# A change to a kernel

A Trainium2 kernel in Tile for eight cores. Each change is traced through the code before it is run; then its result is given, and at the end why.

## The inputs

From the reference program:

~~~python
kernel_name = 'mk_seq_postln_d1_jaxref_r4_69a562'
_drawn_inputs = setup_float32
def setup_float32(seed: int=0):
    np.random.seed(seed)
    _w = jnp.asarray
    def _L0_attn_setup():
        import jax, jax.numpy as jnp
        import numpy as np
        B, L, D = (2, 512, 256)
        H, HD = (16, 64)
        LD = 64
        key = jax.random.key(0)
        ks = jax.random.split(key, 6)
        s = lambda fan_in: 1.0 / np.sqrt(fan_in)
        x_bld = jax.random.normal(ks[0], (B, L, D), dtype=jnp.float32)
        Wq = jax.random.normal(ks[1], (D, H, HD), dtype=jnp.float32) * s(D)
        Wkv_down = jax.random.normal(ks[2], (D, LD), dtype=jnp.float32) * s(D)
        Wk_up = jax.random.normal(ks[3], (LD, H, HD), dtype=jnp.float32) * s(LD)
        Wv_up = jax.random.normal(ks[4], (LD, H, HD), dtype=jnp.float32) * s(LD)
        Wout = jax.random.normal(ks[5], (H, HD, D), dtype=jnp.float32) * s(H * HD)
        return {'x_bld': x_bld, 'Wq': Wq, 'Wkv_down': Wkv_down, 'Wk_up': Wk_up, 'Wv_up': Wv_up, 'Wout': Wout}
    _L0_attn_in = _L0_attn_setup()
    def _L0_ffn_setup():
        import math
        import jax, jax.numpy as jnp
        import numpy as np
        CAPACITY_FACTOR = 1.25
        key = jax.random.key(0)
        ks = jax.random.split(key, 5)
        B, S, H, F, E = (4, 1024, 256, 256, 32)
        scale_in = 1.0 / math.sqrt(H)
        scale_mid = 1.0 / math.sqrt(F)
        return {'x': jax.random.normal(ks[0], (B, S, H), dtype=jnp.float32), 'w_router': jax.random.normal(ks[1], (H, E), dtype=jnp.float32) * scale_in, 'w_gate': jax.random.normal(ks[2], (E, H, F), dtype=jnp.float32) * scale_in, 'w_up': jax.random.normal(ks[3], (E, H, F), dtype=jnp.float32) * scale_in, 'w_down': jax.random.normal(ks[4], (E, F, H), dtype=jnp.float32) * scale_mid}
    _L0_ffn_in = _L0_ffn_setup()
    _d = {'L0_attn_x_bld': _L0_attn_in['x_bld'], 'L0_attn_Wq': _L0_attn_in['Wq'], 'L0_attn_Wkv_down': _L0_attn_in['Wkv_down'], 'L0_attn_Wk_up': _L0_attn_in['Wk_up'], 'L0_attn_Wv_up': _L0_attn_in['Wv_up'], 'L0_attn_Wout': _L0_attn_in['Wout'], 'L0_ffn_w_router': _L0_ffn_in['w_router'], 'L0_ffn_w_gate': _L0_ffn_in['w_gate'], 'L0_ffn_w_up': _L0_ffn_in['w_up'], 'L0_ffn_w_down': _L0_ffn_in['w_down']}
    _x0 = _d['L0_attn_x_bld']
    _d['L0_attn_x_bld'] = jax.random.normal(jax.random.fold_in(jax.random.key(0), 1), (8, 1024, 256), dtype=_x0.dtype)
    del _x0
    return _d
def setup_float32(seed=0):
    import zlib
    import numpy as np
    out = dict(_drawn_inputs(seed))
    spreads = {}
    factors = {}
    for name, (base, spread) in spreads.items():
        noise = np.random.default_rng([zlib.crc32(name.encode()), seed]).standard_normal(out[name].shape)
        drawn = base * np.exp(spread * noise) if base else spread * noise
        out[name] = jnp.asarray(drawn.astype(out[name].dtype))
    for name, factor in factors.items():
        out[name] = (out[name] * factor).astype(out[name].dtype)
    return out
def setup_inputs():
    return {k: jnp.asarray(v).astype(jnp.bfloat16) for k, v in setup_float32(0).items()}
~~~

## The kernel

This version passes the check below.

~~~python
from collections import deque
import numpy as np
import concourse.bass as bass
import concourse.tile as tile
from concourse.libnrt import get_dma_mask_from_physical, logical_to_physical_core_id
from concourse.replica_groups import CoreAddress
from concourse import mybir
BF = mybir.dt.bfloat16
F16 = mybir.dt.float16
F32 = mybir.dt.float32
I32 = mybir.dt.int32
U32 = mybir.dt.uint32
ACT = mybir.ActivationFunctionType
ALU = mybir.AluOpType
AX = mybir.AxisListType
L, D, H, LD, E, F = 1024, 256, 16, 64, 32, 256
NP = H // 2
CAP = 320
S = 32
NJ = E * S // 128
EPS = 1e-5
GROUPS = [(0, 3), (3, 3), (6, 2)]
ALLC = [list(range(8))]
def input_shard_spec():
    return {"L0_attn_x_bld": (("core_a", "core_b", "hbm"), None, None)}
def kernel(tc, ins, outs):
    nc = tc.nc
    x = ins["L0_attn_x_bld"]
    Wq, Wkvd, Wku, Wvu, Wo = (ins["L0_attn_" + n] for n in ("Wq", "Wkv_down", "Wk_up", "Wv_up", "Wout"))
    Wr, Wg, Wu, Wd = (ins["L0_ffn_w_" + n] for n in ("router", "gate", "up", "down"))
    out = outs[0]
    with (
        tc.sbuf_pool(name="const", bufs=1) as cp,
        tc.sbuf_pool(name="work", bufs=2) as wp,
        tc.sbuf_pool(name="pp", bufs=10) as pp,
        tc.tile_pool(name="dram", bufs=1, space=bass.MemoryType.DRAM) as dp,
        tc.tile_pool(name="ps_s", bufs=5, space=bass.MemoryType.PSUM) as ps_s,
        tc.tile_pool(name="ps_y", bufs=1, space=bass.MemoryType.PSUM) as ps_y,
        tc.tile_pool(name="ps_m", bufs=2, space=bass.MemoryType.PSUM) as ps_m,
    ):
        xv = x[0].rearrange("(t p) d -> p t d", p=128)
        xt = [cp.tile([128, n, D], BF, name=f"xt{g}") for g, (_, n) in enumerate(GROUPS)]
        wqv = Wq.rearrange("(k p) h e -> p k (h e)", p=128)
        wqa = cp.tile([128, 2, 128], BF, name="wqa")
        wqb = cp.tile([128, 2, 384], BF, name="wqb")
        wqc = cp.tile([128, 2, 512], BF, name="wqc")
        wku = cp.tile([64, H * LD], BF, name="wku")
        wkv1 = cp.tile([128, 2, 64], BF, name="wkv1")
        wvu = cp.tile([64, H * LD], BF, name="wvu")
        wo = cp.tile([128, NP, D], BF, name="wo", tag="r")
        wr = cp.tile([128, 2, E], BF, name="wr")
        nc.sync.dma_start(xt[0][:], xv[:, 0:3, :])
        nc.scalar.dma_start(wqa[:], wqv[:, :, 0:128])
        nc.scalar.dma_start(wku[:], Wku.rearrange("c h e -> c (h e)"))
        nc.sync.dma_start(wkv1[:], Wkvd.rearrange("(k p) c -> p k c", p=128))
        nc.sync.dma_start(xt[1][:], xv[:, 3:6, :])
        nc.scalar.dma_start(wqb[:], wqv[:, :, 128:512])
        nc.sync.dma_start(xt[2][:], xv[:, 6:8, :])
        nc.sync.dma_start(wqc[:], wqv[:, :, 512:1024])
        nc.sync.dma_start(wvu[:], Wvu.rearrange("c h e -> c (h e)"))
        nc.sync.dma_start(wo[:], Wo.rearrange("(a b) e o -> (b e) a o", b=2))
        nc.sync.dma_start(wr[:], Wr.rearrange("(k p) e -> p k e", p=128))
        def wqs(p, k):
            if p == 0:
                return wqa[:, k, :]
            if p < 4:
                return wqb[:, k, (p - 1) * 128 : p * 128]
            return wqc[:, k, (p - 4) * 128 : (p - 3) * 128]
        ident = cp.tile([128, 128], BF, name="ident")
        nc.gpsimd.memset(ident[:], 0.0)
        nc.gpsimd.affine_select(ident[:], ident[:], [[-1, 128]], ALU.not_equal, 1.0, base=0, channel_multiplier=1)
        bd = cp.tile([128, NP, 128], BF, name="bd", tag="bd")
        nc.gpsimd.memset(bd[:], 0.0)
        wvT = cp.tile([128, NP, 128], BF, name="wvT")
        nc.gpsimd.memset(wvT[:], 0.0)
        tri = cp.tile([128, 128], BF, name="tri")
        nc.gpsimd.memset(tri[:], 1.0)
        nc.gpsimd.affine_select(tri[:], tri[:], [[1, 128]], ALU.is_gt, 0.0, base=0, channel_multiplier=-1)
        ones = cp.tile([128, 128], BF, name="ones")
        nc.gpsimd.memset(ones[:], 1.0)
        iot = cp.tile([128, E * S], F16, name="iot")
        nc.gpsimd.iota(iot[:], [[1, E * S]], base=0, channel_multiplier=0, allow_small_or_imprecise_dtypes=True)
        iof = cp.tile([128, E], F32, name="iof")
        nc.gpsimd.iota(iof[:], [[1, E]], base=0, channel_multiplier=0, allow_small_or_imprecise_dtypes=True)
        one0 = cp.tile([16, 128], F32, name="one0")
        nc.gpsimd.memset(one0[:], 0.0)
        nc.gpsimd.memset(one0[0:1, :], 1.0)
        zt = cp.tile([128, 1, D], BF, name="zt")
        nc.gpsimd.memset(zt[:], 0.0)
        wgu = cp.tile([128, E, 2, 2 * F], BF, name="wgu")
        wd = cp.tile([128, E, 2, D], BF, name="wd")
        xs = [dp.tile([E * S, D], BF, name=f"xs{g}") for g in range(2)]
        ys = [dp.tile([E * S, D], BF, name=f"ys{g}") for g in range(2)]
        for c in range(0, E, 4):
            nc.sync.dma_start(wgu[:, c : c + 4, :, 0:F], Wg[c : c + 4].rearrange("e (k p) f -> p e k f", p=128))
            nc.sync.dma_start(wgu[:, c : c + 4, :, F : 2 * F], Wu[c : c + 4].rearrange("e (k p) f -> p e k f", p=128))
            nc.sync.dma_start(wd[:, c : c + 4], Wd[c : c + 4].rearrange("e (k p) f -> p e k f", p=128))
            if c in (4, 8):
                nc.sync.dma_start(xs[c // 4 - 1][:].rearrange("(a p) d -> p a d", p=128), zt[:].broadcast_to([128, NJ, D]))
        pid = nc.sync.partition_id()
        below = nc.inline_tensor(np.tril(np.ones((8, 8), np.float32), -1), name="below_tab")
        rmask = cp.tile([16, 8], F32, name="rmask")
        nc.sync.dma_start(rmask[:], below[bass.ds(pid, 1), :].broadcast_to([16, 8]))
        load = {"a": 0.0, "v": 0.0}
        def vcopy(o, i):
            nc.vector.tensor_copy(o, i)
        def acopy(o, i):
            nc.scalar.activation(o, i, ACT.Copy)
        def evac(o, i):
            cols = int(np.prod(i.shape[1:]))
            a, v = cols / 1.2 + 51, cols / 0.96 + 65
            if load["a"] + a < load["v"] + v:
                load["a"] += a
                acopy(o, i)
            else:
                load["v"] += v
                vcopy(o, i)
        wkvd = cp.tile([128, 2, 128], BF, name="wkvd")
        xT = [cp.tile([128, 2, n * 128], BF, name=f"xT{g}") for g, (_, n) in enumerate(GROUPS)]
        latT = [cp.tile([128, n * 128], BF, name=f"latT{g}") for g, (_, n) in enumerate(GROUPS)]
        lat = [cp.tile([128, n, LD + 1], BF, name=f"lat{g}") for g, (_, n) in enumerate(GROUPS)]
        tile_of = {}
        for g, (t0, n) in enumerate(GROUPS):
            for t in range(n):
                tile_of[t0 + t] = (g, t)
        def prep_x(g, cpy):
            n = GROUPS[g][1]
            pt = ps_m.tile([128, 2, n * 128], BF, name="pxt", tag="m")
            for t in range(n):
                for k in range(2):
                    nc.tensor.transpose(pt[:, k, t * 128 : t * 128 + 128], xt[g][:, t, k * 128 : k * 128 + 128], ident[:])
            cpy(xT[g][:], pt[:])
        def prep_lat(g, cpy):
            n = GROUPS[g][1]
            pl = ps_m.tile([128, n * 128], F32, name="pl", tag="m")
            for k in range(2):
                nc.tensor.matmul(pl[:], wkvd[:, k, :], xT[g][:, k, :], start=k == 0, stop=k == 1)
            cpy(latT[g][:], pl[:])
            nc.vector.memset(lat[g][:, :, LD : LD + 1], 1.0)
            pn = ps_m.tile([128, n, LD], F32, name="pn", tag="m")
            for t in range(n):
                for k in range(2):
                    nc.tensor.matmul(pn[:, t, :], xT[g][:, k, t * 128 : t * 128 + 128], wkvd[:, k, 0:LD], start=k == 0, stop=k == 1)
            vcopy(lat[g][:, :, 0:LD], pn[:])
        wqT = cp.tile([128, NP, 256], BF, name="wqT", tag="wqT")
        wqf = [cp.tile([128, 2, 128], BF, name=f"wqf{p}") for p in range(NP)]
        def blockdiag(dst, src):
            pv = ps_m.tile([128, NP, 64], BF, name="pv", tag="m")
            for p in range(NP):
                nc.tensor.transpose(pv[:, p, :], src[:, p * 128 : p * 128 + 128], ident[0:64, 0:64])
            vcopy(dst[0:64, :, 0:64], pv[0:64])
            vcopy(dst[64:128, :, 64:128], pv[64:128])
        def fold_t(p0, p1, cpy):
            pq = ps_m.tile([128, p1 - p0, 256], BF, name="pq", tag="m")
            for p in range(p0, p1):
                for k in range(2):
                    nc.tensor.transpose(pq[:, p - p0, k * 128 : k * 128 + 128], wqs(p, k), ident[:])
            cpy(wqT[:, p0:p1, :], pq[:])
        def fold_q(p, cpy):
            pw = ps_m.tile([128, 2, 128], F32, name="pw", tag="m")
            for k in range(2):
                nc.tensor.matmul(pw[:, k, :], wqT[:, p, k * 128 : k * 128 + 128], bd[:, p, :], start=True, stop=True)
            cpy(wqf[p][:], pw[:])
        w2 = cp.tile([128, NP, D], BF, name="w2")
        def fold_out(p):
            pw = ps_m.tile([128, 2, D], F32, name="pw2", tag="m")
            for j in range(2):
                nc.tensor.matmul(pw[:, j, :], wvT[:, p + j, :], wo[:, p + j, :], start=True, stop=True)
            vcopy(w2[:, p : p + 2, :], pw[:])
        qTs = {}
        def proj(g, p):
            W = GROUPS[g][1] * 128
            pq = ps_m.tile([128, W], F32, name="pqp", tag="m")
            for k in range(2):
                nc.tensor.matmul(pq[:], wqf[p][:, k, :], xT[g][:, k, :], start=k == 0, stop=k == 1)
            qT = wp.tile([128, W], BF, name="qT", tag="qT", bufs=4)
            evac(qT[:], pq[:])
            qTs[g, p] = qT
        yns = [cp.tile([128, n, H * LD], BF, name=f"yn{g}", tag=f"yn{g % 2}") for g, (_, n) in enumerate(GROUPS)]
        rcs = cp.tile([128, len(GROUPS), NP, 6], F32, name="rcs")
        pys = {}
        def score(batch):
            tiles = []
            for segs in batch:
                ss = [ps_s.tile([128, 512], F32, name="s", tag="s") for _ in range(2)]
                for g, p, kt, q0, nq, o in segs:
                    kg, kk = tile_of[kt]
                    for h in range(2):
                        nc.tensor.matmul(
                            ss[h][:, o * 128 : (o + nq) * 128],
                            latT[kg][64 * h : 64 * h + 64, kk * 128 : kk * 128 + 128],
                            qTs[g, p][64 * h : 64 * h + 64, q0 * 128 : (q0 + nq) * 128],
                            start=True,
                            stop=True,
                        )
                tiles.append(ss)
            res = []
            for segs, ss in zip(batch, tiles):
                w = (segs[-1][5] + segs[-1][4]) * 128
                pts = []
                for h in range(2):
                    pt = pp.tile([128, 512], BF, name="pt", tag="p")
                    load["a"] += w / 1.2 + 51
                    nc.scalar.activation(pt[:, 0:w], ss[h][:, 0:w], ACT.Exp, scale=0.125)
                    dg = [o for g, p, kt, q0, nq, o in segs if kt == GROUPS[g][0] + q0]
                    while dg:
                        m = 1
                        while m < len(dg) and dg[m] == dg[0] + m:
                            m += 1
                        v = pt[:, dg[0] * 128 : (dg[0] + m) * 128].rearrange("p (m q) -> p m q", m=m)
                        nc.gpsimd.affine_select(v, v, [[0, m], [1, 128]], ALU.is_ge, 0.0, base=0, channel_multiplier=-1)
                        dg = dg[m:]
                    pts.append(pt)
                res.append((segs, pts))
            return res
        def pv_parts(batch):
            parts = []
            for segs, pts in batch:
                for sg in segs:
                    if not parts or parts[-1][0] != sg[:2]:
                        parts.append((sg[:2], []))
                    parts[-1][1].append((sg, pts))
            return parts
        def pv(part):
            (g, p), items = part
            t0, n = GROUPS[g]
            first = (g, p) not in pys
            if first:
                pys[g, p] = ps_y.tile([128, n, 2, LD + 1], F32, name="py", tag="y")
            py = pys[g, p]
            for (_, _, kt, q0, nq, o), pts in items:
                kg, kk = tile_of[kt]
                for h in range(2):
                    for qt in range(q0, q0 + nq):
                        nc.tensor.matmul(
                            py[:, qt, h, :],
                            pts[h][:, (o + qt - q0) * 128 : (o + qt - q0 + 1) * 128],
                            lat[kg][:, kk, :],
                            start=first,
                            stop=kt == max(0, t0 + qt - 1),
                            skip_group_check=True,
                        )
                        first = False
            sg = items[-1][0]
            if (g, p, sg[2], sg[3] + sg[4] - 1) in lastb:
                rc = rcs[:, g, p, 0 : 2 * n].rearrange("p (q h o) -> p q h o", h=2, o=1)
                with tc.high_priority():
                    nc.vector.reciprocal(rc, py[:, :, :, LD : LD + 1])
                    nc.vector.tensor_tensor(
                        yns[g][:, :, p * 128 : p * 128 + 128].rearrange("p q (h c) -> p q h c", h=2),
                        py[:, :, :, 0:LD],
                        rc.broadcast_to([128, n, 2, LD]),
                        ALU.mult,
                    )
                load["v"] += 102 + n * 128 / 0.96 + 70
                return p == NP - 1
            return False
        def rsqrt(var, n, tag):
            ve = wp.tile([128, n], F32, name="ve", tag=tag + "ve")
            nc.vector.tensor_scalar(ve[:], var, EPS, None, ALU.add)
            ti = wp.tile([128, n], I32, name="ti", tag=tag + "ti")
            nc.vector.tensor_scalar(ti[:], ve[:].bitcast(I32), 1, None, ALU.arith_shift_right)
            y = wp.tile([128, n], F32, name="y", tag=tag + "y")
            nc.vector.tensor_scalar(y[:].bitcast(I32), ti[:], -1.0, float(0x5F3759DF), ALU.mult, ALU.add)
            for _ in range(2):
                a = wp.tile([128, n], F32, name="a", tag=tag + "a")
                nc.vector.tensor_tensor(a[:], y[:], y[:], ALU.mult)
                nc.vector.scalar_tensor_tensor(a[:], a[:], -0.5, ve[:], ALU.mult, ALU.mult)
                y2 = wp.tile([128, n], F32, name="y2", tag=tag + "y")
                nc.vector.scalar_tensor_tensor(y2[:], a[:], 1.5, y[:], ALU.add, ALU.mult)
                y = y2
            return y
        def layernorm(r, n, o, tag):
            st = wp.tile([128, n, 6], F32, name="st", tag=tag + "st")
            mv = wp.tile([128, n, 2], F32, name="mv", tag=tag + "mv")
            for t in range(n):
                nc.vector.bn_stats(st[:, t, :], r[:, t, :])
                nc.vector.bn_aggr(mv[:, t, :], st[:, t, :])
            rs = rsqrt(mv[:, :, 1], n, tag)
            for t in range(n):
                nc.vector.tensor_scalar(o[:, t, :], r[:, t, :], mv[:, t, 0:1], rs[:, t : t + 1], ALU.subtract, ALU.mult)
        st_ = {}
        state = {"hold": 0, "tail": False}
        def post(g, tail):
            t0, n = GROUPS[g]
            c1 = acopy if tail else evac
            r = cp.tile([128, n, D], F32, name=f"r{g}", tag="r")
            for t in range(n):
                pyt = ps_m.tile([128, NP, 128], BF, name="pyt", tag="m")
                for p in range(NP):
                    nc.tensor.transpose(pyt[:, p, :], yns[g][:, t, p * 128 : p * 128 + 128], ident[:])
                yT = wp.tile([128, NP, 128], BF, name="yT", tag="yT")
                c1(yT[:], pyt[:])
                yield 520
                po = ps_m.tile([128, D], F32, name="po", tag="m")
                for p in range(NP):
                    nc.tensor.matmul(po[:], yT[:, p, :], w2[:, p, :], start=p == 0, stop=p == NP - 1)
                nc.vector.tensor_tensor(r[:, t, :], po[:], xt[g][:, t, :], ALU.add)
                yield 1050
            x1 = cp.tile([128, n, D], BF, name=f"x1{g}")
            layernorm(r, n, x1, "l1")
            yield -4
            x1T = cp.tile([128, 2, n * 128], BF, name=f"x1T{g}", tag="x1T")
            px = ps_m.tile([128, 2, n * 128], BF, name="px", tag="m")
            for t in range(n):
                for k in range(2):
                    nc.tensor.transpose(px[:, k, t * 128 : t * 128 + 128], x1[:, t, k * 128 : k * 128 + 128], ident[:])
            c1(x1T[:], px[:])
            yield 390
            pl = ps_m.tile([128, n, E], F32, name="plg", tag="m")
            for t in range(n):
                for k in range(2):
                    nc.tensor.matmul(pl[:, t, :], x1T[:, k, t * 128 : t * 128 + 128], wr[:, k, :], start=k == 0, stop=k == 1)
            lg = wp.tile([128, n, E], F32, name="lg", tag="lg")
            vcopy(lg[:], pl[:])
            mx = wp.tile([128, n, 8], F32, name="mx", tag="mx")
            ix = wp.tile([128, n, 8], U32, name="ix", tag="ix")
            for t in range(n):
                nc.vector.max(mx[:, t, :], lg[:, t, :])
                nc.vector.max_index(ix[:, t, :], mx[:, t, :], lg[:, t, :])
            ixf = wp.tile([128, n, 1], F32, name="ixf", tag="ixf")
            vcopy(ixf[:], ix[:, :, 0:1])
            oh = cp.tile([128, n, E], BF, name=f"oh{g}")
            nc.vector.tensor_tensor(
                oh[:], iof[:].unsqueeze(1).broadcast_to([128, n, E]), ixf[:].broadcast_to([128, n, E]), ALU.is_equal
            )
            yield -3
            pr = ps_m.tile([128, n + 1, E], F32, name="pr", tag="m")
            for t in range(n):
                for u in range(t):
                    nc.tensor.matmul(pr[:, t, :], ones[:], oh[:, u, :], start=u == 0, stop=False)
                nc.tensor.matmul(pr[:, t, :], tri[:], oh[:, t, :], start=t == 0, stop=True)
            for t in range(n):
                nc.tensor.matmul(pr[:, n, :], ones[:], oh[:, t, :], start=t == 0, stop=t == n - 1)
            cnt = cp.tile([128, E], F32, name=f"cnt{g}")
            vcopy(cnt[:], pr[:, n, :])
            tmp = wp.tile([128, n, E], F32, name="tmp", tag="tmp")
            nc.vector.tensor_tensor(tmp[:], pr[:, 0:n, :], oh[:], ALU.mult)
            rk = cp.tile([128, n, 1], F32, name=f"rk{g}")
            nc.vector.tensor_reduce(rk[:], tmp[:], AX.X, ALU.add)
            big = wp.tile([128, n, 1], F32, name="big", tag="big")
            nc.vector.tensor_scalar(big[:], rk[:], float(S), 1.0e6, ALU.is_ge, ALU.mult)
            nc.vector.tensor_tensor(big[:], big[:], rk[:], ALU.add)
            slf = cp.tile([128, n, 1], F32, name=f"slf{g}")
            nc.vector.scalar_tensor_tensor(slf[:], ixf[:], float(S), big[:], ALU.mult, ALU.add)
            lm = wp.tile([128, n, E], F32, name="lm", tag="lm")
            nc.vector.tensor_tensor(lm[:], lg[:], mx[:, :, 0:1].broadcast_to([128, n, E]), ALU.subtract)
            le = wp.tile([128, n, E], F32, name="le", tag="le")
            nc.scalar.activation(le[:], lm[:], ACT.Exp)
            st_[g] = dict(x1=x1, oh=oh, cnt=cnt, rk=rk, slf=slf, le=le)
        def gate(g):
            n = GROUPS[g][1]
            gs = wp.tile([128, n, 1], F32, name="gs", tag="gs")
            nc.vector.tensor_reduce(gs[:], st_[g]["le"][:], AX.X, ALU.add)
            gt = cp.tile([128, n, 1], F32, name=f"gt{g}")
            nc.vector.reciprocal(gt[:], gs[:])
            st_[g]["gt"] = gt
        def ffn(xsT, yl, silu=False):
            def up(j):
                if state["tail"]:
                    pg = ps_s.tile([128, 512], F32, name="pg", tag="s")
                else:
                    pg = ps_m.tile([128, 512], F32, name="pg", tag="m")
                for k in range(2):
                    for i in range(4):
                        nc.tensor.matmul(
                            pg[32 * i : 32 * i + 32, :],
                            xsT[:, k, j * 128 + i * S : j * 128 + (i + 1) * S],
                            wgu[:, 4 * j + i, k, :],
                            start=k == 0,
                            stop=k == 1,
                            skip_group_check=True,
                            tile_position=(0, 32 * i),
                        )
                load["a"] += 270
                load["v"] += 670
                th = wp.tile([128, F], BF, name="th", tag="th")
                h = wp.tile([128, F], BF, name="h", tag="h", bufs=4)
                if silu:
                    nc.scalar.activation(th[:], pg[:, 0:F], ACT.Silu)
                    nc.vector.tensor_tensor(h[:], th[:], pg[:, F : 2 * F], ALU.mult)
                else:
                    nc.scalar.activation(th[:], pg[:, 0:F], ACT.Tanh, scale=0.5)
                    sg = wp.tile([128, F], BF, name="sg", tag="sg")
                    nc.vector.scalar_tensor_tensor(sg[:], th[:], 1.0, pg[:, 0:F], ALU.add, ALU.mult)
                    nc.vector.scalar_tensor_tensor(h[:], sg[:], 0.5, pg[:, F : 2 * F], ALU.mult, ALU.mult)
                return h
            def tr(j, h):
                ph = ps_m.tile([128, 2, 128], BF, name="ph", tag="m")
                for f in range(2):
                    nc.tensor.transpose(ph[:, f, :], h[:, f * 128 : f * 128 + 128], ident[:])
                hT = wp.tile([128, 2, 128], BF, name="hT", tag="hT", bufs=3)
                (acopy if state["tail"] else evac)(hT[:], ph[:])
                return hT
            def down(j, hT):
                pd = ps_m.tile([128, D], F32, name="pd", tag="m")
                for f in range(2):
                    for i in range(4):
                        nc.tensor.matmul(
                            pd[32 * i : 32 * i + 32, :],
                            hT[:, f, i * S : i * S + S],
                            wd[:, 4 * j + i, f, :],
                            start=f == 0,
                            stop=f == 1,
                            skip_group_check=True,
                            tile_position=(0, 32 * i),
                        )
                (evac if not state["tail"] else acopy if j % 2 else vcopy)(yl[:, j, :], pd[:])
            hs, hTs = {}, {}
            for j in range(NJ + 4):
                if j < NJ:
                    hs[j] = up(j)
                if 0 <= j - 4 < NJ:
                    down(j - 4, hTs.pop(j - 4))
                yield 900
                if 0 <= j - 2 < NJ:
                    hTs[j - 2] = tr(j - 2, hs.pop(j - 2))
                    yield 150
        def moe_dma(g):
            n = GROUPS[g][1]
            x1, slf = st_[g]["x1"], st_[g]["slf"]
            sl = cp.tile([128, n], U32, name=f"sl{g}")
            vcopy(sl[:], slf[:, :, 0])
            gate(g)
            yield -1
            prev = []
            for t in range(n):
                sc = nc.gpsimd.indirect_dma_start(
                    out=xs[g][:],
                    out_offset=bass.IndirectOffsetOnAxis(ap=sl[:, t : t + 1], axis=0),
                    in_=x1[:, t, :],
                    in_offset=None,
                    bounds_check=E * S - 1,
                    oob_is_err=False,
                )
                for a in prev:
                    tc.declare_no_dep(sc.ins, a.ins, reason="distinct rows")
                prev.append(sc)
                yield -1
            xsl = cp.tile([128, NJ, D], BF, name=f"xsl{g}", tag="xsl")
            ld = nc.sync.dma_start(xsl[:], xs[g][:].rearrange("(a p) d -> p a d", p=128))
            for a in prev:
                tc.add_manual_dep(
                    ld.ins, a.ins.name, mybir.DependencyInfo(mybir.DependencyClass.Sync, mybir.DependencyReason.DATA), reason="scattered rows"
                )
            yield -6
            xsT = cp.tile([128, 2, E * S], BF, name=f"xsT{g}", tag="xsT")
            for a in range(0, NJ, 4):
                pz = ps_m.tile([128, 2, 512], BF, name="pz", tag="m")
                for i in range(4):
                    for k in range(2):
                        nc.tensor.transpose(pz[:, k, i * 128 : i * 128 + 128], xsl[:, a + i, k * 128 : k * 128 + 128], ident[:])
                evac(xsT[:, :, a * 128 : a * 128 + 512], pz[:])
                yield 520
            yl = cp.tile([128, NJ, D], BF, name=f"yl{g}", tag="yl")
            yield from ffn(xsT, yl)
            nc.sync.dma_start(ys[g][:].rearrange("(a p) d -> p a d", p=128), yl[:])
            og = cp.tile([128, n, D], BF, name=f"og{g}")
            nc.vector.memset(og[:], 0.0)
            yield -6
            for t in range(n):
                nc.gpsimd.indirect_dma_start(
                    out=og[:, t, :],
                    out_offset=None,
                    in_=ys[g][:],
                    in_offset=bass.IndirectOffsetOnAxis(ap=sl[:, t : t + 1], axis=0),
                    bounds_check=E * S - 1,
                    oob_is_err=False,
                )
            st_[g]["og"] = [og[:, t, :] for t in range(n)]
        def moe_pe(g):
            n = GROUPS[g][1]
            x1, slf = st_[g]["x1"], st_[g]["slf"]
            P = cp.tile([128, n, E * S], BF, name="P", tag="wqT")
            for t in range(n):
                nc.vector.tensor_scalar(P[:, t, :], iot[:], slf[:, t, :], None, ALU.is_equal)
            xsT = cp.tile([128, 2, E * S], BF, name="xsTp", tag="xsT")
            for c in range(2):
                for k in range(2):
                    px = ps_s.tile([128, 512], F32, name="pxs", tag="s")
                    for t in range(n):
                        nc.tensor.matmul(
                            px[:], x1[:, t, k * 128 : k * 128 + 128], P[:, t, c * 512 : c * 512 + 512], start=t == 0, stop=t == n - 1
                        )
                    (vcopy, acopy)[k](xsT[:, k, c * 512 : c * 512 + 512], px[:])
            PT = cp.tile([128, NJ, n * 128], BF, name="PT", tag="bd")
            for c in range(0, NJ, 4):
                pz = ps_m.tile([128, 4, n * 128], BF, name="pzt", tag="m")
                for j in range(4):
                    for t in range(n):
                        nc.tensor.transpose(pz[:, j, t * 128 : t * 128 + 128], P[:, t, (c + j) * 128 : (c + j + 1) * 128], ident[:])
                (vcopy, acopy)[c // 4](PT[:, c : c + 4, :], pz[:])
            yl = cp.tile([128, NJ, D], BF, name="ylp", tag="yl")
            for _ in ffn(xsT, yl, True):
                pass
            gate(g)
            po = ps_m.tile([128, n, D], F32, name="pog", tag="m")
            for t in range(n):
                for j in range(NJ):
                    nc.tensor.matmul(
                        po[:, t, :], PT[:, j, t * 128 : t * 128 + 128], yl[:, j, :], start=j == 0, stop=j == NJ - 1, skip_group_check=True
                    )
            st_[g]["og"] = [po[:, t, :] for t in range(n)]
        prep_x(0, vcopy)
        vcopy(wkvd[:, :, 0:64], wkv1[:])
        vcopy(wkvd[:, :, 64:128], wkv1[:])
        blockdiag(bd, wku)
        fold_t(0, 1, acopy)
        prep_lat(0, acopy)
        fold_q(0, vcopy)
        fold_t(1, 4, acopy)
        proj(0, 0)
        fold_q(1, vcopy)
        def setup():
            prep_x(1, evac)
            yield 400
            prep_lat(1, evac)
            yield 600
            prep_x(2, evac)
            yield 300
            prep_lat(2, evac)
            yield 400
            blockdiag(wvT, wvu)
            yield 300
            for p in range(0, NP, 2):
                fold_out(p)
                yield 280
        blocks, lastb = [], set()
        for g, (t0, n) in enumerate(GROUPS):
            for p in range(NP):
                blocks += [(g, p, t0 + q, q) for q in range(n)]
                blocks += [(g, p, kt, q) for kt in range(t0 + n) for q in range(max(0, kt - t0 + 1), n)]
                lastb.add(blocks[-1])
        t0s = [t0 for t0, _ in GROUPS]
        steps = []
        for i in range(0, len(blocks), 4):
            segs = []
            for o, (g, p, kt, q) in enumerate(blocks[i : i + 4]):
                if segs and segs[-1][:3] == (g, p, kt) and segs[-1][3] + segs[-1][4] == q and kt != t0s[g] + segs[-1][3]:
                    segs[-1] = segs[-1][:4] + (segs[-1][4] + 1, segs[-1][5])
                else:
                    segs.append((g, p, kt, q, 1, o))
            steps.append(segs)
        order = [(g, p) for g in range(len(GROUPS)) for p in range(NP)]
        need = {}
        for i, segs in enumerate(steps):
            for sg in segs:
                need.setdefault(sg[:2], i // 2)
        bg = deque([setup()])
        def run_bg():
            if state["hold"] > 0:
                state["hold"] -= 1
                return
            while bg:
                try:
                    c = next(bg[0])
                except StopIteration:
                    bg.popleft()
                    continue
                if c < 0:
                    state["hold"] = -c
                return
        done = []
        nproj, nfold = 2, 2
        proj(0, 1)
        ordered = tc.manual_schedule(engines={mybir.EngineType.PE, mybir.EngineType.Activation})
        ordered.__enter__()
        for b in range(len(steps) // 2 + 1):
            batch = steps[2 * b : 2 * b + 2]
            lo = max(0, 2 * b - 3)
            hi = max(0, 2 * b - 1) if batch else len(steps)
            parts = deque(pv_parts(done[lo:hi]))
            jobs = []
            while nfold < NP and need[order[nfold]] <= b + 2:
                jobs.append((fold_q, (nfold, evac)))
                nfold += 1
            if b == 0:
                jobs.append((fold_t, (4, 8, evac)))
            while nproj < len(order) and need[order[nproj]] <= b + 1:
                jobs.append((proj, order[nproj]))
                nproj += 1
            nfill = max(0, 3 - len(jobs))
            def do_part():
                part = parts.popleft()
                if pv(part) and part[0][0] < 2:
                    (bg.appendleft if part[0][0] else bg.append)(post(part[0][0], False))
                    bg.append(moe_dma(part[0][0]))
            def do_job():
                nonlocal nfill
                if jobs:
                    f, a = jobs.pop(0)
                    f(*a)
                elif nfill:
                    nfill -= 1
                    run_bg()
            if len(parts) > 1:
                do_part()
            if batch:
                done += score(batch)
            do_job()
            while parts:
                do_part()
                do_job()
            while jobs or nfill:
                do_job()
        ordered.__exit__(None, None, None)
        state["tail"] = True
        while 1 not in st_:
            for _ in bg.popleft():
                pass
        for _ in post(2, True):
            pass
        fos = []
        def accept(g, thr):
            n = GROUPS[g][1]
            d = st_[g]
            tmp = wp.tile([128, n, E], F32, name="tmp2", tag="tmp")
            nc.vector.tensor_tensor(tmp[:], d["oh"][:], thr[:].unsqueeze(1).broadcast_to([128, n, E]), ALU.mult)
            th = wp.tile([128, n, 1], F32, name="tht", tag="tht")
            nc.vector.tensor_reduce(th[:], tmp[:], AX.X, ALU.add)
            ac = cp.tile([128, n, 1], F32, name=f"ac{g}")
            nc.vector.tensor_tensor(ac[:], d["rk"][:], th[:], ALU.is_lt)
            nc.vector.tensor_tensor(ac[:], ac[:], d["gt"][:], ALU.mult)
            nc.vector.tensor_tensor(d["x1"][:], d["x1"][:], d["x1"][:], ALU.add)
            d["ac"] = ac
        def finalize(g):
            t0, n = GROUPS[g]
            d = st_[g]
            r2 = cp.tile([128, n, D], F32, name="r2", tag="r")
            for t in range(n):
                nc.vector.scalar_tensor_tensor(r2[:, t, :], d["og"][t], d["ac"][:, t, :], d["x1"][:, t, :], ALU.mult, ALU.add)
            fo = cp.tile([128, n, D], BF, name=f"fo{g}", tag=("xsl", "yn1", "yn0")[g])
            layernorm(r2, n, fo, "l2")
            nc.sync.dma_start(out[0].rearrange("(t p) d -> p t d", p=128)[:, t0 : t0 + n, :], fo[:])
            fos.append(fo)
        def send(cc):
            for arm in tc.SwitchCoreId([mybir.EngineType.Pool, mybir.EngineType.SP], n=128):
                me = arm.logical % 8
                phys = [logical_to_physical_core_id(arm.logical - me + r, arm.node_id_4) for r in range(8)]
                masks = [get_dma_mask_from_physical(phys[r], phys[0]) for r in range(8)]
                dst = CoreAddress.from_physical(phys[0])
                if me == 0:
                    cc.wait_entry_barrier(synchronizes=[])
                for g, (t0, n) in enumerate(GROUPS):
                    if me == 0:
                        cc.wait_inc(cc.sems[g], sum(m.bit_count() for m in masks[1:]), acquire=[allos[g][:]])
                        for r in range(1, 8):
                            nc.sync.dma_start(
                                out[r].rearrange("(t p) d -> p t d", p=128)[:, t0 : t0 + n, :],
                                allos[g][r].rearrange("p (t d) -> p t d", t=n),
                            )
                    else:
                        cc.remote_dma(
                            allos[g][me],
                            fos[g][:].rearrange("p t d -> p (t d)"),
                            remote_sem=cc.sems[g],
                            pid=dst.pnc,
                            routing_id=dst.rid,
                            dma_engine_mask=masks[me],
                        )
        mine = cp.tile([16, E], F32, name="mine")
        nc.vector.tensor_tensor(mine[:], st_[0]["cnt"][0:16, :], st_[1]["cnt"][0:16, :], ALU.add)
        nc.vector.tensor_tensor(mine[:], mine[:], st_[2]["cnt"][0:16, :], ALU.add)
        every = cp.tile([16, 8, E], F32, name="every")
        allos = [dp.tile([8, 128, n * D], BF, name=f"allo{g}") for g, (_, n) in enumerate(GROUPS)]
        with tc.collective(replica_groups=ALLC, shared_outs=[every[:]] + [a[:] for a in allos], sems=4) as cc:
            inc = cc.remote_dma_broadcast_einops(every[:], mine[:], remote_sem=cc.sems[3], repeat="R p f -> S p R f")
            cc.wait_inc(cc.sems[3], inc, acquire=[every[:]])
            for b in bg:
                for _ in b:
                    pass
            ev = wp.tile([16, 8, E], F32, name="ev", tag="ev")
            nc.vector.tensor_tensor(ev[:], every[:], rmask[:].unsqueeze(2).broadcast_to([16, 8, E]), ALU.mult)
            off = wp.tile([16, E], F32, name="off", tag="off")
            nc.vector.tensor_reduce(off[:], ev[:].rearrange("p r e -> p e r"), AX.X, ALU.add)
            po = ps_m.tile([128, E], F32, name="pof", tag="m")
            nc.tensor.matmul(po[:], one0[:], off[:], start=True, stop=True)
            thr = [cp.tile([128, E], F32, name=f"thr{g}") for g in range(3)]
            nc.vector.tensor_scalar(thr[0][:], po[:], -1.0, float(CAP), ALU.mult, ALU.add)
            for g in range(2):
                nc.vector.tensor_tensor(thr[g + 1][:], thr[g][:], st_[g]["cnt"][:], ALU.subtract)
                accept(g, thr[g])
                finalize(g)
            moe_pe(2)
            accept(2, thr[2])
            finalize(2)
            send(cc)
~~~

## The check

Each version is built for the chip and then run in the instruction-level simulator with its race detector on. The run must end, and the outputs must be finite and agree with the reference within bounds. A version can fail by a data race, a semaphore race, a deadlock, NaN or inf, wrong values, a read of memory that it has not written, or a refusal by the build. The simulator fills memory that was never written with NaN and refuses most reads of bytes that still belong to an earlier tile. Tile gives a tile its slot at its first write; tiles of one tag take their slots in the order in which the code first writes them, while other ready work may be reordered; a deadlock over slots is found when the kernel is built.

## Change 1, to the kernel above

~~~diff
--- before.py
+++ after.py
@@ -176,7 +176,8 @@
             qT = wp.tile([128, W], BF, name="qT", tag="qT", bufs=4)
             evac(qT[:], pq[:])
             qTs[g, p] = qT
-        yns = [cp.tile([128, n, H * LD], BF, name=f"yn{g}", tag=f"yn{g % 2}") for g, (_, n) in enumerate(GROUPS)]
+        yTs = [cp.tile([128, NP, n * 128], BF, name=f"yT{g}", tag=f"yn{g % 2}") for g, (_, n) in enumerate(GROUPS)]
+        yns = {}
         rcs = cp.tile([128, len(GROUPS), NP, 6], F32, name="rcs")
         pys = {}
         def score(batch):
@@ -221,6 +222,14 @@
                         parts.append((sg[:2], []))
                     parts[-1][1].append((sg, pts))
             return parts
+        newy = []
+        def ytr(g, p):
+            n = GROUPS[g][1]
+            yn = yns.pop((g, p))
+            pyt = ps_m.tile([128, n * 128], BF, name="pyt", tag="m")
+            for t in range(n):
+                nc.tensor.transpose(pyt[:, t * 128 : t * 128 + 128], yn[:, t, :], ident[:])
+            evac(yTs[g][:, p, :], pyt[:])
         def pv(part):
             (g, p), items = part
             t0, n = GROUPS[g]
@@ -244,10 +253,13 @@
             sg = items[-1][0]
             if (g, p, sg[2], sg[3] + sg[4] - 1) in lastb:
                 rc = rcs[:, g, p, 0 : 2 * n].rearrange("p (q h o) -> p q h o", h=2, o=1)
+                yn = wp.tile([128, n, 128], BF, name="yn", tag="yn", bufs=3)
+                yns[g, p] = yn
+                newy.append((g, p))
                 with tc.high_priority():
                     nc.vector.reciprocal(rc, py[:, :, :, LD : LD + 1])
                     nc.vector.tensor_tensor(
-                        yns[g][:, :, p * 128 : p * 128 + 128].rearrange("p q (h c) -> p q h c", h=2),
+                        yn[:].rearrange("p q (h c) -> p q h c", h=2),
                         py[:, :, :, 0:LD],
                         rc.broadcast_to([128, n, 2, LD]),
                         ALU.mult,
@@ -255,50 +267,48 @@
                 load["v"] += 102 + n * 128 / 0.96 + 70
                 return p == NP - 1
             return False
-        def rsqrt(var, n, tag):
+        def layernorm(r, n, o, tag, mv=None):
+            if mv is None:
+                st = wp.tile([128, n, 6], F32, name="st", tag=tag + "st")
+                mv = wp.tile([128, n, 2], F32, name="mv", tag=tag + "mv")
+                for t in range(n):
+                    nc.vector.bn_stats(st[:, t, :], r[:, t, :])
+                    nc.vector.bn_aggr(mv[:, t, :], st[:, t, :])
             ve = wp.tile([128, n], F32, name="ve", tag=tag + "ve")
-            nc.vector.tensor_scalar(ve[:], var, EPS, None, ALU.add)
+            nc.vector.tensor_scalar(ve[:], mv[:, :, 1], EPS, 256.0, ALU.add, ALU.mult)
             ti = wp.tile([128, n], I32, name="ti", tag=tag + "ti")
             nc.vector.tensor_scalar(ti[:], ve[:].bitcast(I32), 1, None, ALU.arith_shift_right)
             y = wp.tile([128, n], F32, name="y", tag=tag + "y")
             nc.vector.tensor_scalar(y[:].bitcast(I32), ti[:], -1.0, float(0x5F3759DF), ALU.mult, ALU.add)
-            for _ in range(2):
+            for c in (-3.0, -12.0):
                 a = wp.tile([128, n], F32, name="a", tag=tag + "a")
-                nc.vector.tensor_tensor(a[:], y[:], y[:], ALU.mult)
-                nc.vector.scalar_tensor_tensor(a[:], a[:], -0.5, ve[:], ALU.mult, ALU.mult)
+                for t in range(n):
+                    nc.vector.scalar_tensor_tensor(a[:, t : t + 1], y[:, t : t + 1], ve[:, t : t + 1], y[:, t : t + 1], ALU.mult, ALU.mult)
                 y2 = wp.tile([128, n], F32, name="y2", tag=tag + "y")
-                nc.vector.scalar_tensor_tensor(y2[:], a[:], 1.5, y[:], ALU.add, ALU.mult)
+                nc.vector.scalar_tensor_tensor(y2[:], a[:], c, y[:], ALU.add, ALU.mult)
                 y = y2
-            return y
-        def layernorm(r, n, o, tag):
-            st = wp.tile([128, n, 6], F32, name="st", tag=tag + "st")
-            mv = wp.tile([128, n, 2], F32, name="mv", tag=tag + "mv")
-            for t in range(n):
-                nc.vector.bn_stats(st[:, t, :], r[:, t, :])
-                nc.vector.bn_aggr(mv[:, t, :], st[:, t, :])
-            rs = rsqrt(mv[:, :, 1], n, tag)
-            for t in range(n):
-                nc.vector.tensor_scalar(o[:, t, :], r[:, t, :], mv[:, t, 0:1], rs[:, t : t + 1], ALU.subtract, ALU.mult)
+            for t in range(n):
+                nc.vector.tensor_scalar(o[:, t, :], r[:, t, :], mv[:, t, 0:1], y[:, t : t + 1], ALU.subtract, ALU.mult)
         st_ = {}
-        state = {"hold": 0, "tail": False}
+        state = {"turn": 0, "tail": False, "ready": False}
         def post(g, tail):
             t0, n = GROUPS[g]
             c1 = acopy if tail else evac
+            while not state["ready"]:
+                yield 0
             r = cp.tile([128, n, D], F32, name=f"r{g}", tag="r")
-            for t in range(n):
-                pyt = ps_m.tile([128, NP, 128], BF, name="pyt", tag="m")
-                for p in range(NP):
-                    nc.tensor.transpose(pyt[:, p, :], yns[g][:, t, p * 128 : p * 128 + 128], ident[:])
-                yT = wp.tile([128, NP, 128], BF, name="yT", tag="yT")
-                c1(yT[:], pyt[:])
-                yield 520
+            st = wp.tile([128, n, 6], F32, name="st", tag="l1st")
+            mv = wp.tile([128, n, 2], F32, name="mv", tag="l1mv")
+            for t in range(n):
                 po = ps_m.tile([128, D], F32, name="po", tag="m")
                 for p in range(NP):
-                    nc.tensor.matmul(po[:], yT[:, p, :], w2[:, p, :], start=p == 0, stop=p == NP - 1)
+                    nc.tensor.matmul(po[:], yTs[g][:, p, t * 128 : t * 128 + 128], w2[:, p, :], start=p == 0, stop=p == NP - 1)
                 nc.vector.tensor_tensor(r[:, t, :], po[:], xt[g][:, t, :], ALU.add)
+                nc.vector.bn_stats(st[:, t, :], r[:, t, :])
+                nc.vector.bn_aggr(mv[:, t, :], st[:, t, :])
                 yield 1050
             x1 = cp.tile([128, n, D], BF, name=f"x1{g}")
-            layernorm(r, n, x1, "l1")
+            layernorm(r, n, x1, "l1", mv)
             yield -4
             x1T = cp.tile([128, 2, n * 128], BF, name=f"x1T{g}", tag="x1T")
             px = ps_m.tile([128, 2, n * 128], BF, name="px", tag="m")
@@ -376,7 +386,7 @@
                 load["v"] += 670
                 th = wp.tile([128, F], BF, name="th", tag="th")
                 h = wp.tile([128, F], BF, name="h", tag="h", bufs=4)
-                if silu:
+                if silu or (silu is None and state["tail"]):
                     nc.scalar.activation(th[:], pg[:, 0:F], ACT.Silu)
                     nc.vector.tensor_tensor(h[:], th[:], pg[:, F : 2 * F], ALU.mult)
                 else:
@@ -418,6 +428,8 @@
                     yield 150
         def moe_dma(g):
             n = GROUPS[g][1]
+            while g not in st_:
+                yield 0
             x1, slf = st_[g]["x1"], st_[g]["slf"]
             sl = cp.tile([128, n], U32, name=f"sl{g}")
             vcopy(sl[:], slf[:, :, 0])
@@ -453,7 +465,7 @@
                 evac(xsT[:, :, a * 128 : a * 128 + 512], pz[:])
                 yield 520
             yl = cp.tile([128, NJ, D], BF, name=f"yl{g}", tag="yl")
-            yield from ffn(xsT, yl)
+            yield from ffn(xsT, yl, None)
             nc.sync.dma_start(ys[g][:].rearrange("(a p) d -> p a d", p=128), yl[:])
             og = cp.tile([128, n, D], BF, name=f"og{g}")
             nc.vector.memset(og[:], 0.0)
@@ -525,6 +537,7 @@
             for p in range(0, NP, 2):
                 fold_out(p)
                 yield 280
+            state["ready"] = True
         blocks, lastb = [], set()
         for g, (t0, n) in enumerate(GROUPS):
             for p in range(NP):
@@ -547,19 +560,26 @@
             for sg in segs:
                 need.setdefault(sg[:2], i // 2)
         bg = deque([setup()])
+        holds = {}
         def run_bg():
-            if state["hold"] > 0:
-                state["hold"] -= 1
-                return
-            while bg:
-                try:
-                    c = next(bg[0])
-                except StopIteration:
-                    bg.popleft()
-                    continue
-                if c < 0:
-                    state["hold"] = -c
-                return
+            for i in (0, 1):
+                k = (state["turn"] + i) % 2
+                while k < len(bg):
+                    gen = bg[k]
+                    if holds.get(id(gen), 0) > 0:
+                        holds[id(gen)] -= 1
+                        break
+                    try:
+                        c = next(gen)
+                    except StopIteration:
+                        del bg[k]
+                        continue
+                    if c == 0:
+                        break
+                    if c < 0:
+                        holds[id(gen)] = -c
+                    state["turn"] = 1 - k
+                    return
         done = []
         nproj, nfold = 2, 2
         proj(0, 1)
@@ -576,6 +596,8 @@
                 nfold += 1
             if b == 0:
                 jobs.append((fold_t, (4, 8, evac)))
+            while newy:
+                jobs.append((ytr, newy.pop(0)))
             while nproj < len(order) and need[order[nproj]] <= b + 1:
                 jobs.append((proj, order[nproj]))
                 nproj += 1
@@ -583,6 +605,8 @@
             def do_part():
                 part = parts.popleft()
                 if pv(part) and part[0][0] < 2:
+                    while newy:
+                        ytr(*newy.pop(0))
                     (bg.appendleft if part[0][0] else bg.append)(post(part[0][0], False))
                     bg.append(moe_dma(part[0][0]))
             def do_job():
@@ -608,6 +632,8 @@
         while 1 not in st_:
             for _ in bg.popleft():
                 pass
+        while newy:
+            ytr(*newy.pop(0))
         for _ in post(2, True):
             pass
         fos = []
@@ -633,15 +659,16 @@
             layernorm(r2, n, fo, "l2")
             nc.sync.dma_start(out[0].rearrange("(t p) d -> p t d", p=128)[:, t0 : t0 + n, :], fo[:])
             fos.append(fo)
-        def send(cc):
+        def send(cc, gs):
             for arm in tc.SwitchCoreId([mybir.EngineType.Pool, mybir.EngineType.SP], n=128):
                 me = arm.logical % 8
                 phys = [logical_to_physical_core_id(arm.logical - me + r, arm.node_id_4) for r in range(8)]
                 masks = [get_dma_mask_from_physical(phys[r], phys[0]) for r in range(8)]
                 dst = CoreAddress.from_physical(phys[0])
-                if me == 0:
+                if me == 0 and gs[0] == 0:
                     cc.wait_entry_barrier(synchronizes=[])
-                for g, (t0, n) in enumerate(GROUPS):
+                for g in gs:
+                    t0, n = GROUPS[g]
                     if me == 0:
                         cc.wait_inc(cc.sems[g], sum(m.bit_count() for m in masks[1:]), acquire=[allos[g][:]])
                         for r in range(1, 8):
@@ -684,4 +711,4 @@
             moe_pe(2)
             accept(2, thr[2])
             finalize(2)
-            send(cc)
+            send(cc, [0, 1, 2])
~~~

### Trace

1. Hunks in order.
 - `yns` tiles become `yTs` `[128, NP, n*128]` under tags yn0/yn1; `yns` becomes a dict.
 - `newy` and `ytr` are added: transposes into a ps_m "pyt" tile, then `evac` to `yTs[g][:, p, :]`.
 - `pv` writes a wp tile "yn", bufs=3.
 - `rsqrt` is merged into `layernorm` with scaled Newton steps and an optional `mv`.
 - `post` waits for `ready`, drops its own transposes, and computes the statistics per tile.
 - `ffn` accepts `silu=None`; `moe_dma` waits for `st_`.
 - `setup` sets `ready`; `run_bg` alternates two generators with separate holds.
 - `ytr` is issued as a job, as a flush in `do_part`, and after the loop.
 - `send` takes a list.

2. Shapes and space. yT0 has 8*384*2 = 6144 bytes per partition, the size of the old yn0. The wp tag "yn" adds 3*768 = 2304 bytes, and the removed wp "yT" frees 2*2048. Space shrinks. `pyt` is 768 bytes, inside one bank. Its transposes are bf16 into bf16 with 128-column unit-step runs, which matches the Trainium skill's PSUM page on transposes of 2-byte elements: every pair is an aligned word.

3. Layout. Old `yT[:, p, :]` for tile t was the transpose of `yns[g][:, t, p*128:...]`. New `yTs[g][:, p, t*128:...]` is the transpose of `yn[:, t, :]` of pair p. The `po` matmul takes that slice with `w2[:, p, :]`: same product.

4. Newton arithmetic. ve = 256(var+eps), y0 ≈ 1/sqrt(ve). First pass: a = y0²·ve, y = (a-3)·y0 = -2·y1, where y1 is the Newton iterate. Second pass: a = 4·y1²·ve, so (a-12)(-2·y1) = 8·y1(3 - y1²·ve) = 16·y2. Since y2 ≈ 1/(16·sqrt(var+eps)), the result is 1/sqrt(var+eps), with the right sign. The scalars are `[128,1]` fp32 columns, legal for VectorE. Tag "y" has two slots; the third tile replaces y0, last read in pass one. `mv` is fully written before `layernorm(..., mv)`.

5. Does setup, now delayed by `ytr` jobs, still come before its readers? Blocks per pair are 6, 15, 15, so 48+120+120 = 288 blocks, 72 steps, 36 batches plus one. need for (0,p) is 6p//8: p2..p7 give 1,2,3,3,4,5; (1,0) gives 6, (1,1) 7, (1,2) 9.
 - b=0: fold 2, fold 3, fold_t, proj 2; nfill 0.
 - b=1: fold 4, fold 5, proj 3; 0.
 - b=2: fold 6, proj 4, proj 5; 0. pv finishes p0 and p1.
 - b=3: fold 7, ytr 0, ytr 1, proj 6; 0.
 - b=4: ytr 2, proj 7; nfill 1, so `prep_x(1)` runs.
 - b=5: ytr 3, proj(1,0), which reads `xT[1]`, written at b=4; nfill 1. Turn is 1 with one generator, so the second trip of `for i in (0, 1)` reaches k=0 and runs `prep_lat(1)`.
 - b=6: `score` on blocks 48..55 reads `latT[1]` for kt=3,4,5, issued at b=5.
 The margin is a single call, but it holds. pv reads `lat[1]` first at b=7. At b=7 jobs are ytr 6, nfill 2: `prep_x(2)` and `prep_lat(2)`, long before proj(2,0) at b=20.

6. Can yn's three slots close a cycle with `py` (one slot) and ordered PE? A fourth live yn would block the normalise, then the next pv, then `ytr`. pv at batch b covers blocks 8b-12..8b-5. b=2 ends p0, p1. b=3 ends p2 before the ytr jobs: three live. b=4 ends p3 with p2 live: two. b=5 ends p4, p5 with p3 live: three at most. b=6 ends p6 with p4, p5 live: three. b=7 ends p7 with p6 pending: two. All jobs drain within their batch. Later groups end about one pair every two batches. No fourth is reached.

7. Does post read yTs before every `ytr`? On the last pair `do_part` flushes `newy` before appending post. Pair 6 may sit in `jobs`, but `run_bg` is called only when `jobs` is empty. Pair (2,7) ends at b=36 and is flushed after the loop, before `post(2, True)`. All writes precede the reads in code.

8. Slot of yT2 (tag yn0) needs yT0's readers issued first on ordered PE. `ytr(2,0)`: last block 182, step 45, pv at b=24, job at b=25. Post 0 is queued at b=7; setup has five more work yields, done near b=10 at about two fills a batch; the three `po` groups follow around b=11-12. Tag r: r0 takes wo's slot after the last `fold_out`, which `ready` enforces. `fo1` and `fo2` come after posts 1 and 2.

9. Could moe_dma(0) and moe_dma(1), now able to interleave, cross on xsl, xsT, yl (one slot each)? PE and ACT are ordered: writing xsT1 before moe 0's last `up`, or yl1 before its last `down`, could close a cycle. Post 0 spends about 13 slots with holds, so moe 0 starts near b=17 and is probably in its -6 hold when post 1 arrives at b=22. The queue is then `[post1, moe0, moe1]`; moe 1 cannot run until post 1 is deleted.
 During post 1's six steps and holds moe 0 gets about 10 productive calls. Then moe 1's four -1 yields give moe 0 two calls in three (about 8), and the -6 hold gives about 7 more: about 25 when moe 1 writes xsT1. moe 0's last `up` is its 15th such call and the end its 22nd, and yl1 comes later still. The count is approximate, but the slack against 15 is large. The xsl1 load needs only moe 0's first two calls.

10. Tail. If generators remain they run in deque order, moe 0 before moe 1, so no crossing. `while g not in st_: yield 0` cannot spin, because post 1 is left of moe 1. Held ids end at 0 before deletion, so a reused id carries no stale hold.

11. `silu=None`: in the tail, Silu(g)·u equals 0.5(tanh(g/2)+1)·g·u. `send(cc, [0, 1, 2])` repeats the old loop, with the barrier at `gs[0] == 0`.

12. Weighing. No certain fault was found. The riskiest new access is `score` at b=6 reading `latT[1]`, closed by the `prep_lat(1)` call that the second trip of `for i in (0, 1)` makes at b=5. The interleaved moe generators come second, with slack by count. The forecast is a pass, with residual risk of a slot deadlock.

Verdict before the run: it passes the check (chance of passing: 83 in 100).

### Result

The version passed the check.

## Why change 1 passed

A near version deadlocked:

~~~text
concourse.bass_interp.DeadlockException: Deadlock detected!
Tile r0_791 (needed by I-803, InstTensorTensor from kernel.py::304) is waiting for a slot of tag 'r' of pool 'const' (bufs=1); all of that tag's slots are held by wo_123.
Tile pl_869 (needed by I-870, InstMatmult from kernel.py::137) is waiting for a slot of tag 'm' of pool 'ps_m' (bufs=2); all of that tag's slots are held by po_794, po_857.
If the tiles on a line above must be live at the same time, raise bufs= for their tag or give some of them another tag.
Core 0, ins I-804, InstBNStats from kernel.py::305 deadlocked waiting for instruction I-803, InstTensorTensor from kernel.py::304 to complete in instruction I-804
[cut]
~~~

From that version to this one:

~~~diff
--- before.py
+++ after.py
@@ -291,8 +291,10 @@
                 nc.vector.tensor_scalar(o[:, t, :], r[:, t, :], mv[:, t, 0:1], y[:, t : t + 1], ALU.subtract, ALU.mult)
         st_ = {}
-        state = {"turn": 0, "tail": False}
+        state = {"turn": 0, "tail": False, "ready": False}
         def post(g, tail):
             t0, n = GROUPS[g]
             c1 = acopy if tail else evac
+            while not state["ready"]:
+                yield 0
             r = cp.tile([128, n, D], F32, name=f"r{g}", tag="r")
             st = wp.tile([128, n, 6], F32, name="st", tag="l1st")
@@ -536,4 +538,5 @@
                 fold_out(p)
                 yield 280
+            state["ready"] = True
         blocks, lastb = [], set()
         for g, (t0, n) in enumerate(GROUPS):
~~~

The tightest place is tag "r" of `cp`, with one slot: `wo` holds it until the last `fold_out`, and `r0` is written next. The old `run_bg` drove only `bg[0]`, so setup ended before `post(0, ...)` began. The new one alternates two generators, and post 0 joins behind setup in batch 7, before `prep_x(2)`, `prep_lat(2)`, `blockdiag(wvT, wvu)` and four `fold_out` calls.

By the printed loops, the near version then issues the first `po`, `prep_x(2)`, the second `po`, `prep_lat(2)`. The message fits: `r0_791` waits for the slot held by `wo_123`, and `pl_869` waits for tag 'm', held by `po_794` and `po_857`. The first `po` keeps its slot until the `r0` add has read it, and that add needs `wo` released by the `fold_out` matmuls; those stand behind the `pl` matmul on PE, whose order `manual_schedule` fixes. The cycle closes.

Here `while not state["ready"]: yield 0` makes post give its turn back, and setup sets `ready` only after its last `fold_out`. In batch 10 setup ends and post goes on. The deciding rule, one slot freed only after its last reader, comes from the message and the `tag="r"` lines.

On a chip. No chip run of this version is shown, and a pass in the simulator leaves that open.

The trace in hindsight. The forecast was right. Step 8 decided it: "which `ready` enforces" closes the tag-r hazard in one clause, without spelling out the PE cycle through `po` and `pl`. Step 12 ranked the `latT[1]` read as riskiest, while the near version broke at tag r.

No step's conclusion is false there. Step 8's "around b=11-12" is slightly late: by the fills, the first `po` group falls in batch 10 and the other two in batch 11. Recounted: 288 blocks and 72 steps, the fills of batches 4 to 7, at most three live yn, the factors -2 and 16, and moe 0's last `up` at call 15.

Step 9 rested on approximate counts ("probably in its -6 hold"); the pass settles that doubt for the build and the simulator.

To carry over. When a change lets background generators interleave that used to run one after another, list every one-slot tag they share, and check that the earlier tile's last reader is issued, on the fixed-order engine, before the later tile's first write and whatever waits on it.
